# A change to a kernel

A Trainium2 kernel in Tile for eight cores. Each change is traced through the code before it is run; then its result is given, and at the end why.

## The inputs

From the reference program:

~~~python
kernel_name = 'mk_audio_tower_d1_tok_audfeat768_r4_4eade9'
~~~

The reference program's inputs, by name, type and shape, before any split over the cores:

~~~text
x: bfloat16 [128, 125, 192]
L0_tok_gamma: bfloat16 [192]
L0_tok_beta: bfloat16 [192]
L0_tok_w: bfloat16 [192]
L0_tok_b: bfloat16 [1]
L0_attn_w_qkv: bfloat16 [192, 2304]
L0_attn_w_out: bfloat16 [768, 192]
L0_attn_b_out: bfloat16 [192]
L0_ffn_shared_gate: bfloat16 [192, 384]
L0_ffn_shared_up: bfloat16 [192, 384]
L0_ffn_shared_down: bfloat16 [384, 192]
L0_ffn_routed_gate: bfloat16 [3, 192, 384]
L0_ffn_routed_up: bfloat16 [3, 192, 384]
L0_ffn_routed_down: bfloat16 [3, 384, 192]
L0_ffn_router_w: bfloat16 [192, 3]
L0_ffn_routing_bias: bfloat16 [3]
~~~

## The kernel

This version passes the check below. Parts that the changes do not touch are left out, as marked.

~~~python
import numpy as np
import ml_dtypes
from contextlib import ExitStack
import concourse.bass as bass
import concourse.tile as tile
from concourse import mybir
BF = mybir.dt.bfloat16
F32 = mybir.dt.float32
I32 = mybir.dt.int32
ACT = mybir.ActivationFunctionType
ALU = mybir.AluOpType
AX = mybir.AxisListType
ET = mybir.EngineType
NB, NT, KP, D = 16, 125, 87, 192
H, DH, E, I = 12, 64, 3, 384
HP = H // 2
INNER = H * DH
BS = [4, 4, 4, 4]
NG = len(BS)
OB = [sum(BS[:g]) for g in range(NG)]
MB = max(BS)
PM = 116
def gt(g):
    return BS[g] * KP
def nch(g):
    return -(-gt(g) // PM)
def cn(g):
    return -(-gt(g) // nch(g))
def c0(g, c):
    return min(c * cn(g), gt(g) - cn(g))
EPS = 1e-5
BIG = 1e26
TAB = "exp_and_others"
TAB0 = "natural_log_exp_and_others"
def input_shard_spec():
    return {"x": (("core_a", "core_b", "hbm"), None, None)}
def kernel(tc, ins, outs):
    nc = tc.nc
# ... lines 39 to 46 left out
    with ExitStack() as es:
        cp = es.enter_context(tc.sbuf_pool(name="const", bufs=1))
        wk = es.enter_context(tc.sbuf_pool(name="work", bufs=2))
        pp = es.enter_context(tc.psum_pool(name="ps", bufs=8))
        es.enter_context(tc.manual_schedule(engines={ET.PE, ET.Activation, ET.DVE, ET.Pool}))
        TT = nc.vector.tensor_tensor
        STT = nc.vector.scalar_tensor_tensor
        TS = nc.vector.tensor_scalar
        MM = nc.tensor.matmul
        def ps(dtype=F32):
            return pp.tile([128, 512 if dtype == F32 else 1024], dtype, name="bank", tag="bank")
        dma = nc.sync.dma_start
        cb = cp.tile([128, 128 + KP], BF, name="cb")
        tri = cp.tile([128, NT], F32, name="tri")
        x_sb = cp.tile([128, NB, D], BF, name="x_sb")
        gb = cp.tile([128, 3, D], BF, name="gb")
        b0 = cp.tile([128, 1], BF, name="b0")
        xv = x[:, :, :].rearrange("b n d -> n b d")
        def load_x(g):
            dma(out=x_sb[:NT, OB[g]:OB[g] + BS[g], :], in_=xv[:, OB[g]:OB[g] + BS[g], :])
        hb = BS[0] // 2
        dma(out=x_sb[:NT, 0:hb, :], in_=xv[:, 0:hb, :])
        dma(out=x_sb[:NT, hb:BS[0], :], in_=xv[:, hb:BS[0], :])
        dma(out=gb[:, 0, :], in_=ins["L0_tok_gamma"][:].partition_broadcast(128))
        dma(out=gb[:, 1, :], in_=ins["L0_tok_w"][:].partition_broadcast(128))
        dma(out=cb[:, :], in_=cb_d[:, :])
        dma(out=tri[:, :], in_=tri_d[:, :])
        dma(out=gb[:, 2, :], in_=ins["L0_tok_beta"][:].partition_broadcast(128))
        dma(out=b0[:, :], in_=ins["L0_tok_b"][:].partition_broadcast(128))
        load_x(1)
        wqkv = cp.tile([128, 2, 3 * INNER], BF, name="wqkv")
        dma(out=wqkv[:, 0, :], in_=ins["L0_attn_w_qkv"][0:128, :])
        dma(out=wqkv[64:128, 1, :], in_=ins["L0_attn_w_qkv"][128:192, :])
# ... lines 80 to 82 left out
        iota = cb[:, 128:128 + KP]
        dma(out=x_sb[NT:NT + 1, :, :], in_=ins["L0_attn_b_out"][:].partition_broadcast(NB).unsqueeze(0))
        wo = cp.tile([128, HP, D], BF, name="wo")
        dma(out=wo[:, :, :], in_=ins["L0_attn_w_out"][:, :].rearrange("(a p) d -> p a d", p=128))
        rw = cp.tile([128, 3, E], BF, name="rw")
        rwd = ins["L0_ffn_router_w"]
        dma(out=rw[:, 0, :], in_=rwd[0:128, :])
        dma(out=rw[0:64, 1, :], in_=rwd[128:192, :])
        dma(out=rw[64:128, 1, :], in_=rwd[0:64, :])
        dma(out=rw[:, 2, :], in_=rwd[64:192, :])
        rb = cp.tile([128, E], BF, name="rb")
        dma(out=rb[:, :], in_=ins["L0_ffn_routing_bias"][:].partition_broadcast(128))
        wgu = cp.tile([128, 2, 2, 4, I], BF, name="wgu")
        for j, nm in enumerate(("gate", "up")):
            s = ins["L0_ffn_shared_" + nm]
            r = ins["L0_ffn_routed_" + nm]
            dma(out=wgu[:, 0, j, 0, :], in_=s[0:128, :])
            dma(out=wgu[0:64, 1, j, 0, :], in_=s[128:192, :])
            dma(out=wgu[:, 0, j, 1:4, :], in_=r[:, 0:128, :].rearrange("e k i -> k e i"))
            dma(out=wgu[0:64, 1, j, 1:4, :], in_=r[:, 128:192, :].rearrange("e k i -> k e i"))
        wd = cp.tile([128, 4, 3, D], BF, name="wd")
        dma(out=wd[:, 0, :, :], in_=ins["L0_ffn_shared_down"][:, :].rearrange("(a p) d -> p a d", p=128))
        dma(out=wd[:, 1:4, :, :].rearrange("p e a d -> p (e a) d"),
            in_=ins["L0_ffn_routed_down"][:, :, :].rearrange("e (a p) d -> p (e a) d", p=128))
        ones = cp.tile([128, 1], BF, name="ones")
        P = cp.tile([128, NB, 2 * PM + KP], BF, name="P")
        V1 = [cp.tile([128, MB, H, DH + 1], BF, name=f"V{i}") for i in range(2)]
        zz = cp.tile([128, NB, H], F32, name="zz")
        am = cp.tile([128, 4], F32, name="am")
        fl = cp.tile([128, 1], F32, name="fl")
        epst = cp.tile([128, 1], F32, name="epst")
        nc.gpsimd.memset(epst[:, :], EPS)
        mhalf = cp.tile([128, MB], F32, name="mhalf")
        nmr = cp.tile([128, NB], F32, name="nmr")
        nc.gpsimd.memset(mhalf[:, :], -0.5)
        nc.gpsimd.memset(P[96:128, 0:BS[0], PM:PM + KP], 1.0)
        nc.vector.memset(wqkv[0:64, 1, :], 0.0)
        nc.vector.memset(V1[0][:, :, :, DH:], 1.0)
        warm = cp.tile([128, 512], BF, name="warm")
        nc.vector.memset(warm[:, :], 0.0)
        nc.gpsimd.memset(P[96:128, OB[1]:OB[2], PM:PM + KP], 1.0)
        nc.gpsimd.memset(V1[1][:, :, :, DH:], 1.0)
        nc.gpsimd.memset(ones[:, :], 1.0)
        nc.gpsimd.memset(fl[:, :], 0.0)
        nc.gpsimd.memset(P[:, 0:OB[1], PM + KP:], 0.0)
        nc.gpsimd.memset(P[96:128, OB[2]:, PM:PM + KP], 1.0)
        last = range(OB[NG - 1], NB)
        P3 = cp.tile([128, 3, 7 * KP], BF, name="P3")
        def fills():
            nc.gpsimd.memset(P[:, :, 0:PM], 0.0)
            nc.gpsimd.memset(P[:, OB[1]:, PM + KP:], 0.0)
            nc.gpsimd.memset(P3[:, :, 0:3 * KP], 0.0)
            nc.gpsimd.memset(P3[:, :, 4 * KP:], 0.0)
            nc.gpsimd.memset(P3[96:128, :, 3 * KP:4 * KP], 1.0)
            nc.gpsimd.memset(wgu[64:128, 1, :, :, :].bitcast(F32), 0.0)
        nc.scalar.preload_act_table_set(TAB0)
        gw = cp.tile([128, D], F32, name="gw")
        junk = cp.tile([128, 2, D], F32, name="junk")
        bw = cp.tile([128, D], F32, name="bw")
        gj = cp.tile([128, D], F32, name="gj")
        gsum = cp.tile([128, 1], F32, name="gsum")
        bsum = cp.tile([128, 1], F32, name="bsum")
        csum = cp.tile([128, 1], F32, name="csum")
        xn = cp.tile([128, NB, D], BF, name="xn")
        rank = cp.tile([128, NB], F32, name="rank")
        sc = cp.tile([128, NB], F32, name="sc")
        rstd = cp.tile([128, NB], F32, name="rstd")
        mv = cp.tile([128, NB, 2], F32, name="mv")
        G = [dict() for _ in range(NG)]
        MC = max(nch(g) for g in range(NG))
# ... lines 153 to 156 left out
        due = {}
        def defer(d, f):
            due.setdefault(ticks[0] + d, []).append(f)
        def run(fs):
            for f in fs:
                ticks[0] += 1
                for q in due.pop(ticks[0], []):
                    q()
                f()
        def chain(fs, first=1, per=1):
            for i, f in enumerate(fs):
                defer(first + i // per, f)
        def flush():
            while due:
                ticks[0] += 1
                for q in due.pop(ticks[0], []):
                    q()
        def sel_a(g, per=1):
# ... lines 175 to 178 left out
            dot = wk.tile([128, MB], F32, name="dot")
            st = wk.tile([128, MB, 6], F32, name="st")
            t = wk.tile([128, 6, MB], F32, name="tsm")
            ib = wk.tile([128, MB], I32, name="ib")
            s3 = wk.tile([128, 3, MB], BF, name="s3")
# ... lines 184 to 186 left out
            def bn(i):
                nc.vector.bn_stats(out=st[:n, i, :], in_=x_sb[:n, bs[i], :])
            def ag(i):
                nc.vector.bn_aggr(out=mv[:n, bs[i], :], in_=st[:n, i, :])
# ... lines 191 to 196 left out
            def sq():
                TT(out=y2, in0=y, in1=y, op=ALU.mult)
            def vy():
                STT(out=a, in0=var, scalar=EPS, in1=y2, op0=ALU.add, op1=ALU.mult)
            def wf():
                TS(out=a, in0=a, scalar1=-0.5, scalar2=1.5, op0=ALU.mult, op1=ALU.add)
            def yw():
                TT(out=y, in0=y, in1=a, op=ALU.mult)
# ... lines 205 to 244 left out
            B = lambda i: (lambda: bn(i))
            A = lambda i: (lambda: ag(i))
            T = lambda i: (lambda: dt(i))
# ... lines 248 to 262 left out
        def sel_b(g):
            bs = range(OB[g], OB[g] + BS[g])
            n = NT
            s3 = G[g]["s3"]
            if g == 0:
                sr = [ps() for _ in bs]
                row = lambda i: sr[i][:n, 0:n]
            else:
                sr = [ps() for _ in range(-(-BS[g] // 4))]
                row = lambda i: sr[i // 4][:n, (i % 4) * n:(i % 4 + 1) * n]
            for i, b in enumerate(bs):
                for k in range(3):
                    MM(row(i), lhsT=s3[:n, k, i:i + 1].to_broadcast([n, n]), rhs=ident[:n, :n], start=(k == 0), stop=(k == 2))
            jk = wk.tile([128, 2, NT], BF, name="jk")
            def rk(b, i):
                STT(out=jk[:n, i % 2], in0=row(i), scalar=sc[:n, b:b + 1], in1=tri[:n],
                    op0=ALU.subtract, op1=ALU.is_gt, accum_out=rank[:n, b:b + 1])
            def oh(b):
                TS(out=P[:n, b, PM:PM + KP], in0=iota[:n], scalar1=rank[:n, b:b + 1], scalar2=None, op0=ALU.is_equal)
                if g == NG - 1 and b - OB[g] < 3:
                    nc.gpsimd.tensor_copy(out=P3[:n, b - OB[g], 3 * KP:4 * KP], in_=P[:n, b, PM:PM + KP])
            for i, b in enumerate(bs):
                rk(b, i)
                if i > 0:
                    oh(b - 1)
            oh(bs[-1])
        def sel_c(g):
            n = NT
            T = gt(g)
            G[g]["xnT"] = xnT = wk.tile([128, 2, MB * KP], BF, name="xnT")
            for k in range(2):
                gx = ps()
                for i in range(BS[g]):
                    b = OB[g] + i
                    MM(gx[:, i * KP:(i + 1) * KP], lhsT=xn[:n, b, k * 64:k * 64 + 128], rhs=P[:n, b, PM:PM + KP],
                       start=True, stop=True)
                if k == 0 or g > 0:
                    nc.scalar.copy(out=xnT[:, k, 0:T], in_=gx[:, 0:T])
                else:
                    nc.vector.tensor_copy(out=xnT[:, k, 0:T], in_=gx[:, 0:T])
        def alloc_qkv(g):
            G[g]["qT"] = wk.tile([128, HP, MB * KP], BF, name="qT")
            G[g]["kT"] = wk.tile([128, HP, MB * KP], BF, name="kT")
            G[g]["oT"] = wk.tile([128, HP, MB * KP], BF, name="oT", bufs=3)
        def qk_unit(g, p):
            xnT = G[g]["xnT"]
            T = gt(g)
# ... lines 310 to 331 left out
        def at_r(g, u, mx=False):
            qT, kT = G[g]["qT"], G[g]["kT"]
            b, hf = divmod(u, 2)
            bs = slice(b * KP, (b + 1) * KP)
            w = 3 * KP
            def scores(T, a, bb, start):
                for j in range(3):
                    for par in range(2):
                        r = slice(par * 64, par * 64 + 64)
                        MM(T[par][:KP, j * KP:(j + 1) * KP], lhsT=a[r, hf * 3 + j, bs], rhs=bb[r, hf * 3 + j, bs],
                           start=start, stop=True, skip_group_check=not start)
            if mx:
                S = [ps(), ps()]
                scores(S, qT, kT, True)
                nm = wk.tile([128, 2, 3], BF, name="nm", bufs=1)
                for par in range(2):
                    nc.vector.tensor_reduce(out=nm[:KP, par], in_=S[par][:KP, 0:w].rearrange("p (j m) -> p j m", j=3),
                                            axis=AX.X, op=ALU.max, negate=True)
            T = [ps(), ps()]
            if mx:
                for par in range(2):
                    for j in range(3):
                        MM(T[par][:KP, j * KP:(j + 1) * KP], lhsT=nm[:KP, par, j:j + 1].to_broadcast([KP, KP]),
                           rhs=ident[:KP, :KP], start=(j == 0), stop=False, skip_group_check=True)
            scores(T, kT, qT, not mx)
            at = wk.tile([128, 2, w], BF, name="at", bufs=4)
            for par in range(2):
                nc.scalar.activation(out=at[:KP, par, :], in_=T[par][:KP, 0:w], func=ACT.Exp, scale=DH ** -0.5)
            G[g]["at", u] = at
        def at_c(g, u):
            at = G[g]["at", u]
            b, hf = divmod(u, 2)
            O = ps()
            for j in range(3):
                for par in range(2):
                    i = 2 * j + par
                    MM(O[:KP, i * (DH + 1):(i + 1) * (DH + 1)], lhsT=at[:KP, par, j * KP:(j + 1) * KP],
                       rhs=V1[g % 2][:KP, b, hf * 6 + i, :], start=True, stop=True)
            if hf == 0:
                G[g]["o", b] = wk.tile([128, H, DH], BF, name="o", bufs=3)
            Ov = O[:KP, 0:6 * (DH + 1)].rearrange("p (h d) -> p h d", h=6)
            hs = slice(hf * 6, hf * 6 + 6)
            z = zz[:KP, OB[g] + b, hs]
            nc.vector.reciprocal(out=z, in_=Ov[:, :, DH])
            ob = G[g]["o", b]
            defer(1, lambda: TT(out=ob[:KP, hs, :], in0=Ov[:, :, 0:DH], in1=z.unsqueeze(2).to_broadcast([KP, 6, DH]), op=ALU.mult))
        def at_x(g, b):
            o = G[g]["o", b]
            tp = ps(BF)
            for p in range(HP):
                nc.tensor.transpose(tp[:, p * 88:p * 88 + KP], in_=o[:KP, 2 * p:2 * p + 2, :].rearrange("p h d -> p (h d)"),
                                    identity=ident[:KP, :KP])
            nc.scalar.copy(out=G[g]["oT"][:, :, b * KP:(b + 1) * KP], in_=tp[:, 0:HP * 88].rearrange("p (a n) -> p a n", a=HP)[:, :, 0:KP])
        def alloc_ffn(g):
            G[g]["h"] = wk.tile([128, MC, D], F32, name="h", bufs=3)
            G[g]["hn"] = wk.tile([128, MC, 2 * D], BF, name="hn")
            G[g]["hnT"] = wk.tile([128, 3, MB * KP], BF, name="hnT")
            G[g]["lp"] = None
        def wout(g, c):
            n = cn(g)
            hp = ps()
            hs = hp[:n, 0:D]
            if g == NG - 1 and c < 2:
                bl = list(range((2 * n - 1) // KP + 1))
                pl = lambda b: P3[:NT + 1, b, 3 * KP - b * KP + c:3 * KP - b * KP + c + 2 * (n - 1) + 1:2]
                ol = lambda p: G[g]["oT"][:, p, c:c + 2 * (n - 1) + 1:2]
            else:
                t0 = c0(g, c)
                bl = list(range(t0 // KP, (t0 + n - 1) // KP + 1))
                pl = lambda b: P[:NT + 1, OB[g] + b, PM + t0 - b * KP:PM + t0 - b * KP + n]
                ol = lambda p: G[g]["oT"][:, p, t0:t0 + n]
            for i, b in enumerate(bl):
                MM(hs, lhsT=pl(b), rhs=x_sb[:NT + 1, OB[g] + b, :], start=(i == 0), stop=False)
            for p in range(HP):
                MM(hs, lhsT=ol(p), rhs=wo[:, p, :], start=False, stop=(p == HP - 1))
            st = wk.tile([128, 6], F32, name="st2")
            nc.vector.bn_stats(out=st[:n, :], in_=hs)
            nc.scalar.copy(out=G[g]["h"][:n, c, :], in_=hs)
            m2 = wk.tile([128, 4], F32, name="m2", bufs=4)
            def stat():
                nc.vector.bn_aggr(out=m2[:n, 0:2], in_=st[:n, :])
                rsqrt(m2[:n, 2:3], m2[:n, 1:2], m2[:n, 3:4])
                if g == NG - 1:
                    nc.gpsimd.tensor_scalar(out=m2[:n, 3:4], in0=m2[:n, 0:1], scalar1=m2[:n, 2:3], scalar2=-1.0,
                                            op0=ALU.mult, op1=ALU.mult)
            G[g]["m2", c] = m2
            if g == NG - 1:
                stat()
                chain([lambda: None, lambda: None, lambda: ln_a(g, c), lambda: ln_b(g, c)])
            else:
                chain([stat, lambda: None, lambda: None, lambda: ln_a(g, c), lambda: ln_b(g, c)])
        def ln_a(g, c):
            n = cn(g)
            h, m2 = G[g]["h"], G[g]["m2", c]
            hf = wk.tile([128, D], F32, name="hf", bufs=3)
# ... lines 427 to 432 left out
        def ln_b(g, c):
            n = cn(g)
            hn, hf = G[g]["hn"], G[g]["hf", c]
            (nc.vector if g == NG - 1 else nc.gpsimd).tensor_tensor(out=hn[:n, c, D:], in0=hf[:n], in1=hn[:n, c, 0:D], op=ALU.subtract)
        def tr(g, c):
            n = cn(g)
            hn, hnT = G[g]["hn"], G[g]["hnT"]
            tp = ps(BF)
            for k in range(3):
                nc.tensor.transpose(tp[:, k * PM:k * PM + n], in_=hn[:n, c, k * 128:(k + 1) * 128], identity=ident[:n, :n])
            nc.scalar.copy(out=hnT[:, :, c0(g, c):c0(g, c) + n], in_=tp[:, 0:3 * PM].rearrange("p (k n) -> p k n", k=3)[:, :, 0:n])
        def router(g):
            n = cn(g)
            NCH = nch(g)
            hnT = G[g]["hnT"]
            lp = ps()
            for c in range(NCH):
                for k in range(3):
                    MM(lp[:n, c * E:(c + 1) * E], lhsT=hnT[:, k, c0(g, c):c0(g, c) + n], rhs=rw[:, k, :],
                       start=(k == 0), stop=(k == 2))
            r = wk.tile([128, 4, MC, E], F32, name="r")[:, :, 0:NCH, :]
            m = wk.tile([128, 2, MC, 1], F32, name="m")[:, :, 0:NCH, :]
            TT(out=r[:n, 0], in0=lp[:n, 0:NCH * E].rearrange("p (c e) -> p c e", c=NCH),
               in1=rb[:n].unsqueeze(1).to_broadcast([n, NCH, E]), op=ALU.add)
            nc.scalar.activation(out=r[:n, 1], in_=r[:n, 0], func=ACT.Exp, scale=-1.0)
            G[g]["cw"] = cw = wk.tile([128, MC, E], F32, name="cw")[:, 0:NCH, :]
            kp = r[:n, 2]
            chain([
                lambda: TS(out=r[:n, 1], in0=r[:n, 1], scalar1=1.0, scalar2=None, op0=ALU.add),
                lambda: nc.vector.reciprocal(out=r[:n, 0], in_=r[:n, 1]),
                lambda: nc.vector.tensor_reduce(out=m[:n, 0], in_=r[:n, 0], axis=AX.X, op=ALU.min),
                lambda: TT(out=r[:n, 1], in0=r[:n, 0], in1=m[:n, 0].to_broadcast([n, NCH, E]), op=ALU.not_equal),
                lambda: TT(out=m[:n, 1], in0=r[:n, 1, :, 1:2], in1=r[:n, 1, :, 2:3], op=ALU.mult),
                lambda: (TS(out=kp[:, :, 0:1], in0=m[:n, 1], scalar1=-1.0, scalar2=1.0, op0=ALU.mult, op1=ALU.add),
                         STT(out=kp[:, :, 1:2], in0=m[:n, 1], scalar=1.0, in1=r[:n, 1, :, 2:3], op0=ALU.add, op1=ALU.subtract),
                         nc.vector.tensor_copy(out=kp[:, :, 2:3], in_=r[:n, 1, :, 2:3])),
                lambda: TT(out=r[:n, 1], in0=kp, in1=r[:n, 0], op=ALU.mult),
                lambda: nc.vector.tensor_reduce(out=m[:n, 0], in_=r[:n, 1], axis=AX.X, op=ALU.add),
                lambda: nc.vector.reciprocal(out=m[:n, 1], in_=m[:n, 0]),
                lambda: TS(out=r[:n, 3], in0=r[:n, 1], scalar1=0.5, scalar2=None, op0=ALU.mult),
                lambda: TT(out=cw[:n], in0=r[:n, 3], in1=m[:n, 1].to_broadcast([n, NCH, E]), op=ALU.mult)], per=2 if g == NG - 1 else 1)
        def gu_units(g):
            G[g]["hT"] = hT = wk.tile([128, 4, 3, MB * KP], BF, name="hT")
            T = gt(g)
            hnT = G[g]["hnT"]
            def unit(e, it):
                q = []
                for j in range(2):
                    q.append(ps())
                    for k in range(2):
                        MM(q[j][:, 0:T], lhsT=wgu[:, k, j, e, it * 128:(it + 1) * 128], rhs=hnT[:, k, 0:T],
                           start=(k == 0), stop=(k == 1))
                th = wk.tile([128, 4 * PM], F32, name="th", bufs=3)
                sg = wk.tile([128, 4 * PM], BF, name="sg", bufs=3)
                nc.scalar.activation(out=th[:, 0:T], in_=q[0][:, 0:T], func=ACT.Tanh, scale=0.5)
                if g == NG - 1:
                    pool = 2 if it == 0 and e < 3 else 1
                else:
                    pool = (0, 2, 1)[it] if e == 3 else (0, 2, 2)[it]
                if g == NG - 2 and 3 * e + it >= 7:
                    pool = min(pool, 1)
                if pool:
                    us = wk.tile([128, 4 * PM], BF, name="us", bufs=3)
                    nc.scalar.copy(out=us[:, 0:T], in_=q[1][:, 0:T])
                def fin():
                    if pool == 2:
                        nc.gpsimd.tensor_tensor(out=hT[:, e, it, 0:T], in0=us[:, 0:T], in1=sg[:, 0:T], op=ALU.mult)
                    elif pool:
                        TT(out=hT[:, e, it, 0:T], in0=us[:, 0:T], in1=sg[:, 0:T], op=ALU.mult)
                    else:
                        TT(out=hT[:, e, it, 0:T], in0=q[1][:, 0:T], in1=sg[:, 0:T], op=ALU.mult)
                defer(1, lambda: STT(out=sg[:, 0:T], in0=th[:, 0:T], scalar=1.0, in1=q[0][:, 0:T], op0=ALU.add, op1=ALU.mult))
                defer(2, fin)
            return [lambda e=e, it=it: unit(e, it) for e in range(4) for it in range(3)]
        def dn_units(g):
            hT, h, cw = G[g]["hT"], G[g]["h"], G[g]["cw"]
            n = cn(g)
            y = wk.tile([128, MC, D + 2], BF, name="y")
            def unit(c):
                dn = [ps(), ps()]
                for e in range(4):
                    for it in range(3):
                        MM(dn[e // 2][:n, (e % 2) * D:(e % 2 + 1) * D], lhsT=hT[:, e, it, c0(g, c):c0(g, c) + n],
                           rhs=wd[:, e, it, :], start=(it == 0), stop=(it == 2))
                a = wk.tile([128, D], F32, name="a", bufs=4)
                def acc(e):
                    STT(out=(y[:n, c, 0:D] if e == 3 else a[:n]), in0=dn[e // 2][:n, (e % 2) * D:(e % 2 + 1) * D],
                        scalar=(cw[:n, c, e - 1:e] if e else 0.5), in1=(a[:n] if e else h[:n, c, :]),
                        op0=ALU.mult, op1=ALU.add)
                if g == NG - 2:
                    nc.scalar.activation(out=a[:n], in_=dn[0][:n, 0:D], func=ACT.Copy, scale=0.5)
                    defer(1, lambda: nc.gpsimd.tensor_tensor(out=a[:n], in0=a[:n], in1=h[:n, c, :], op=ALU.add))
                    for e in range(1, 4):
                        defer(e + 1, lambda e=e: acc(e))
                    return
                acc(0)
                for e in range(1, 4):
                    defer(e, lambda e=e: acc(e))
            us = [lambda c=c: unit(c) for c in range(nch(g))]
            return us + [lambda: defer(4, lambda: send(g, y))]
        ov = out[:, :, :].rearrange("b k d -> (b k) d").rearrange("(r t) d -> t r d", r=8)
        def store(g, c, ev):
            s = c * cn(g) - c0(g, c)
            t0 = OB[g] * KP + c0(g, c)
            dma(out=ov[t0 + s:t0 + cn(g)], in_=ev[s:cn(g), :, 0:D])
        def send(g, y):
            ev = [wk.tile([128, 8, D + 2], BF, name=f"ev{c}") for c in range(nch(g))]
            es2 = ExitStack()
            cc = es2.enter_context(tc.collective(replica_groups=[list(range(8))],
                                                 shared_outs=[e[:cn(g), :, 0:D] for e in ev], sems=1))
            (recv,) = cc.sems
            inc = 0
            for c in range(nch(g)):
                inc += cc.remote_dma_broadcast_einops(ev[c][:cn(g), :, 0:D], y[:cn(g), c, 0:D], remote_sem=recv,
                                                      repeat="R p f -> S p R f")
            def rest():
                cc.wait_inc(recv, inc, acquire=[e[:cn(g), :, 0:D] for e in ev])
                es2.close()
                for c in range(nch(g)):
                    store(g, c, ev[c])
            defer(7 if g == NG - 2 else 8, rest)
        def finish(g):
            h, hnT = G[g]["h"], G[g]["hnT"]
            n = cn(g)
            W = [2 * n, n]
            hf = wk.tile([128, 4, 3, MB * KP], BF, name="hT")[:, :, :, :].rearrange("p e i t -> p (e i t)")
            hx = [hf[:, 0:24 * n].rearrange("p (f t) -> p f t", f=12), hf[:, 24 * n:36 * n].rearrange("p (f t) -> p f t", f=12)]
            ys = [wk.tile([128, 2 * D], BF, name="y0", bufs=1), wk.tile([128, D + 2], BF, name="y1", bufs=1)]
            ev = [wk.tile([128, 8, 2 * D], BF, name="evl0", bufs=1), wk.tile([128, 8, D + 2], BF, name="evl1", bufs=1)]
            G[g]["ev"] = ev[1]
            a = [wk.tile([128, D], F32, name=f"al{c}", bufs=1) for c in range(3)]
            stacks = [ExitStack(), ExitStack()]
            cc = {}
            op = {}
            ov2 = out[:, :, :].rearrange("b k d -> (b k) d").rearrange("(r t) d -> r t d", r=8)
            t0 = OB[g] * KP
            def glu(i, f0, nf, pool):
                w = W[i]
                q = [ps(), ps()]
                for j in range(2):
                    for m in range(nf):
                        e, it = divmod(f0 + m, 3)
                        for k in range(2):
                            MM(q[j][:, m * w:(m + 1) * w], lhsT=wgu[:, k, j, e, it * 128:(it + 1) * 128],
                               rhs=hnT[:, k, i * 2 * n:i * 2 * n + w], start=(k == 0), stop=(k == 1))
                w *= nf
                th = wk.tile([128, 4 * PM], F32, name="th", bufs=3)[:, 0:w]
                sg = wk.tile([128, 4 * PM], BF, name="sg", bufs=3)[:, 0:w]
                us = wk.tile([128, 4 * PM], BF, name="us", bufs=3)[:, 0:w]
                nc.scalar.activation(out=th, in_=q[0][:, 0:w], func=ACT.Tanh, scale=0.5)
                nc.scalar.copy(out=us, in_=q[1][:, 0:w])
                ho = hx[i][:, f0:f0 + nf, :].rearrange("p f w -> p (f w)")
                defer(1, lambda: STT(out=sg, in0=th, scalar=1.0, in1=q[0][:, 0:w], op0=ALU.add, op1=ALU.mult))
                defer(2, lambda: (nc.gpsimd if pool else nc.vector).tensor_tensor(out=ho, in0=us, in1=sg, op=ALU.mult))
            def down(e, c, its=(0, 1, 2), pool=False):
                dn = op[e, c] = op[e, c] if (e, c) in op else ps()
                i, cs = (0, slice(c * n, (c + 1) * n)) if c < 2 else (1, slice(0, n))
                for it in its:
                    MM(dn[:n, 0:D], lhsT=hx[i][:, 3 * e + it, cs], rhs=wd[:, e, it, :], start=(it == 0), stop=(it == 2))
                if its[-1] < 2:
                    return
                w = G[g]["cw"][:n, c, e - 1:e] if e else 0.5
                r = a[c][:n] if e else h[:n, c, :]
                o = a[c][:n] if e < 3 else ys[i][:n, (c % 2) * D:(c % 2 + 1) * D]
                if pool:
                    t = wk.tile([128, D], F32, name="td", bufs=2)
                    nc.scalar.activation(out=t[:n], in_=dn[:n, 0:D], func=ACT.Copy, scale=w)
                    defer(1, lambda: nc.gpsimd.tensor_tensor(out=o, in0=t[:n], in1=r, op=ALU.add))
                else:
                    STT(out=o, in0=dn[:n, 0:D], scalar=w, in1=r, op0=ALU.mult, op1=ALU.add)
            def flag():
                zf = zz[:KP].rearrange("p b h -> p (b h)")
                nc.vector.tensor_reduce(out=am[:KP, 0:1], in_=zf, axis=AX.X, op=ALU.max)
                nc.vector.tensor_reduce(out=am[:KP, 1:2], in_=zf, axis=AX.X, op=ALU.min)
                chain([lambda: (TS(out=am[:KP, 2:3], in0=am[:KP, 0:1], scalar1=BIG, scalar2=None, op0=ALU.is_lt),
                                TS(out=am[:KP, 3:4], in0=am[:KP, 1:2], scalar1=1.0 / BIG, scalar2=None, op0=ALU.is_gt)),
                       lambda: TT(out=am[:KP, 2:3], in0=am[:KP, 2:3], in1=am[:KP, 3:4], op=ALU.mult),
                       lambda: TS(out=fl[:KP], in0=am[:KP, 2:3], scalar1=-1.0, scalar2=1.0, op0=ALU.mult, op1=ALU.add),
                       lambda: nc.vector.tensor_copy(out=ys[1][:PM, D:], in_=fl[:PM].to_broadcast([PM, 2]))])
            def enter(i):
                cc[i] = stacks[i].enter_context(tc.collective(replica_groups=[list(range(8))], shared_outs=[ev[i][:n]], sems=1))
            def send(i):
                cc[i, 0] = cc[i].remote_dma_broadcast_einops(ev[i][:n], ys[i][:n, :], remote_sem=cc[i].sems[0], repeat="R p f -> S p R f")
            def recv(i):
                cc[i].wait_inc(cc[i].sems[0], cc[i, 0], acquire=[ev[i][:n]])
                stacks[i].close()
                if i == 0:
                    dma(out=ov2[:, t0:t0 + 2 * n, :].rearrange("r (p c) d -> p r (c d)", c=2), in_=ev[0][:n, :, :])
                else:
                    dma(out=ov2[:, t0 + 2 * n:t0 + 3 * n, :].rearrange("r p d -> p r d"), in_=ev[1][:n, :, 0:D])
            A = [lambda f=f: glu(0, 2 * f, 2, f < 2) for f in range(6)]
            B = [lambda e=e: glu(1, 3 * e, 3, False) for e in range(4)]
            dA = [[lambda e=e, c=c: down(e, c, pool=(e == 0 or (e == 1 and c == 0))) for c in range(2)] for e in range(4)]
            dB = [lambda e=e: down(e, 2, pool=e == 0) for e in range(3)]
            dB += [lambda: down(3, 2, (0, 1)), lambda: down(3, 2, (2,))]
            return A, B, dA, dB, flag, enter, send, recv
        def att(g, mx=False):
            nu = 2 * BS[g]
            def step(u):
                if u % 2 == 1 and u >= 3:
                    at_x(g, u // 2 - 1)
                if u == 6 and g < NG - 1:
                    wout(g, 0)
                at_c(g, u)
                if u + 2 < nu:
                    at_r(g, u + 2, mx)
            return [lambda u=u: step(u) for u in range(nu)]
        def post(g):
            ws = [lambda c=c: wout(g, c) for c in range(0 if g == NG - 1 else 1, nch(g))]
            return [lambda: at_x(g, BS[g] - 1)] + ws + [lambda c=c: tr(g, c) for c in range(nch(g))] + ([lambda: router(g)] if g < NG - 1 else [])
        def merge(a, b, ins=(), at=()):
            na, nb = len(a), len(b)
            r = []
            i = k = 0
            for j in range(nb + 1):
                while k < len(ins) and at[k] <= j:
                    r.append(ins[k])
                    k += 1
                while i < na and (2 * i + 1) * nb <= 2 * j * na:
                    r.append(a[i])
                    i += 1
                if j < nb:
                    r.append(b[j])
            return r + a[i:] + list(ins[k:])
        wp = ps()
        for _ in range(17):
            MM(wp[:, :], lhsT=warm[:, 0:128], rhs=warm[:, :], start=True, stop=True)
        sel_a(0)
        sel_b(0)
        sel_c(0)
        q0 = qkv_units(0)
        run([lambda: sel_a(1, 2)] + q0[:7] + [lambda: None, lambda: sel_b(1)] + q0[7:] + [lambda: sel_c(1), fills])
        nop = lambda: None
        run([lambda: at_r(0, 0), lambda: at_r(0, 1)])
        gu = dn = []
        L = [[], [1, 2, 4, 5, 7, 9, 11], [1, 2, 4, 5, 7, 9, 11], [1, 2, 3, 4, 5, 6, 7]]
        for g in range(NG):
            alloc_ffn(g)
            pre = [lambda: sel_a(g + 2, 2 if g == 0 else 1)] if g + 2 < NG else []
# ... lines 672 to 678 left out
            gu = gu_units(g - 1) if g > 0 else []
            late = []
            if g == NG - 1:
                gu, late = gu[:7], gu[7:]
            if g == 0:
                Q = qk[:8] + sel[:1] + qk[8:] + [nop] + sel[1:]
            else:
                Q = dn[:1] + qk[:1] + dn[1:2] + qk[1:2] + dn[2:] + qk[2:] + gu[:6] + sel[:1] + gu[6:10] + sel[1:] + gu[10:]
            nxt = [lambda: at_r(g + 1, 0), lambda: at_r(g + 1, 1)] if g + 1 < NG else []
            run(pre + merge(att(g), Q, post(g - 1) if g > 0 else (), L[g]) + nxt)
            dn = dn_units(g - 1) if 0 < g < NG - 1 else []
        gl = NG - 1
        R = lambda: router(gl)
        W = [lambda c=c: wout(gl, c) for c in range(3)]
        Tr = [lambda c=c: tr(gl, c) for c in range(3)]
        A, B, dA, dB, flag, enter, lsend, recv = finish(gl)
        run(late[:1] + [lambda: at_x(gl, BS[gl] - 1)] + W[:2] + late[1:3] + Tr[:1] + [flag] + late[3:4] + Tr[1:2] + W[2:] + late[4:])
        dl = dn_units(gl - 1)
        run(A[:2] + dl[:1] + A[2:3] + dl[1:2] + Tr[2:] + dl[2:] + [R] + A[3:4] + dA[0] + A[4:6] + dA[1]
            + B[:1] + dA[2] + [lambda: enter(0)] + B[1:2] + dA[3] + [lambda: lsend(0)] + B[2:3] + dB[:1] + B[3:] + dB[1:2]
            + [lambda: recv(0)] + dB[2:4] + [lambda: enter(1)] + dB[4:] + [lambda: lsend(1), lambda: recv(1)])
        flush()
        bp = ps()
        n = cn(gl)
        MM(bp[:1, 0:8], lhsT=ones[:n, 0:1], rhs=G[gl]["ev"][:n, :, D:D + 1].rearrange("p r o -> p (r o)"), start=True, stop=True)
        bad = cp.tile([1, 1], mybir.dt.int32, name="bad")
        nbf = cp.tile([1, 1], F32, name="nbf")
        nc.vector.tensor_reduce(out=nbf[:], in_=bp[:1, 0:8], axis=AX.X, op=ALU.add)
        nc.vector.tensor_copy(out=bad[:], in_=nbf[:])
        nbad = nc.values_load(bad[:1, :1], min_val=0, max_val=8 * 128)
        def fb_att(g):
            alloc_ffn(g)
            return [lambda: at_r(g, 0, True), lambda: at_r(g, 1, True)] + att(g, True) + [nop, nop] + sum([[f, nop, nop] for f in post(g) + ([lambda: router(g)] if g == NG - 1 else [])], [nop] * 6)
        with tc.If(nbad > 0):
            for g in range(NG):
                sel_c(g)
                for stage in (qkv_units, fb_att):
                    run(stage(g))
                    flush()
                if g < NG - 1:
                    run(gu_units(g))
                    flush()
                    run(dn_units(g))
                else:
                    A, B, dA, dB, flag, enter, lsend, recv = finish(g)
                    run([flag] + A + [nop] * 3 + sum(dA, []) + [nop, lambda: enter(0), lambda: lsend(0), lambda: recv(0)])
                    run(B + [nop] * 3 + dB + [nop, lambda: enter(1), lambda: lsend(1), lambda: recv(1)])
                flush()
~~~

## The check

Each version is built for the chip and then run in the instruction-level simulator with its race detector on. The run must end, and the outputs must be finite and agree with the reference within bounds. A version can fail by a data race, a semaphore race, a deadlock, NaN or inf, wrong values, a read of memory that it has not written, or a refusal by the build. The simulator fills memory that was never written with NaN and refuses most reads of bytes that still belong to an earlier tile. Tile gives a tile its slot at its first write; tiles of one tag take their slots in the order in which the code first writes them, while other ready work may be reordered; a deadlock over slots is found when the kernel is built. The race detector takes semaphore waits and drains, with what follows from them, as order. Queue order serves between TensorE's matmuls and transposes, except in the row-tile case below; on another engine it does not order a compute instruction's write after an earlier compute instruction's read, whatever the distance. It also counts as data races, when nothing orders them, two engines on one PSUM bank and 32-partition quadrant, reads included; two matmuls from different row tiles of one tiling mode into one bank and quadrant; and two Pool instructions in which different Q7 cores both read or both write the same 16 partitions, the cores being counted from each operand's start partition. A wait on an engine's compute instruction covers its earlier compute instructions. Most reads of SBUF or PSUM bytes last written under another tensor's name are refused, padding included.

## Change 1, to the kernel above

~~~diff
--- before.py
+++ after.py
@@ -20,6 +20,8 @@
 OB = [sum(BS[:g]) for g in range(NG)]
 MB = max(BS)
 PM = 116
+PL, PR = 2 * KP, 145
+PAIR = (2, 3)
 def gt(g):
     return BS[g] * KP
 def nch(g):
@@ -105,7 +107,7 @@
         dma(out=wd[:, 1:4, :, :].rearrange("p e a d -> p (e a) d"),
             in_=ins["L0_ffn_routed_down"][:, :, :].rearrange("e (a p) d -> p (e a) d", p=128))
         ones = cp.tile([128, 1], BF, name="ones")
-        P = cp.tile([128, NB, 2 * PM + KP], BF, name="P")
+        P = cp.tile([128, NB, PL + KP + PR], BF, name="P")
         V1 = [cp.tile([128, MB, H, DH + 1], BF, name=f"V{i}") for i in range(2)]
         zz = cp.tile([128, NB, H], F32, name="zz")
         am = cp.tile([128, 4], F32, name="am")
@@ -115,25 +117,20 @@
         mhalf = cp.tile([128, MB], F32, name="mhalf")
         nmr = cp.tile([128, NB], F32, name="nmr")
         nc.gpsimd.memset(mhalf[:, :], -0.5)
-        nc.gpsimd.memset(P[96:128, 0:BS[0], PM:PM + KP], 1.0)
+        nc.gpsimd.memset(P[96:128, 0:BS[0], PL:PL + KP], 1.0)
         nc.vector.memset(wqkv[0:64, 1, :], 0.0)
         nc.vector.memset(V1[0][:, :, :, DH:], 1.0)
         warm = cp.tile([128, 512], BF, name="warm")
         nc.vector.memset(warm[:, :], 0.0)
-        nc.gpsimd.memset(P[96:128, OB[1]:OB[2], PM:PM + KP], 1.0)
+        nc.gpsimd.memset(P[96:128, OB[1]:OB[2], PL:PL + KP], 1.0)
         nc.gpsimd.memset(V1[1][:, :, :, DH:], 1.0)
         nc.gpsimd.memset(ones[:, :], 1.0)
         nc.gpsimd.memset(fl[:, :], 0.0)
-        nc.gpsimd.memset(P[:, 0:OB[1], PM + KP:], 0.0)
-        nc.gpsimd.memset(P[96:128, OB[2]:, PM:PM + KP], 1.0)
-        last = range(OB[NG - 1], NB)
-        P3 = cp.tile([128, 3, 7 * KP], BF, name="P3")
+        nc.gpsimd.memset(P[:, 0:OB[1], PL + KP:], 0.0)
+        nc.gpsimd.memset(P[96:128, OB[2]:, PL:PL + KP], 1.0)
         def fills():
-            nc.gpsimd.memset(P[:, :, 0:PM], 0.0)
-            nc.gpsimd.memset(P[:, OB[1]:, PM + KP:], 0.0)
-            nc.gpsimd.memset(P3[:, :, 0:3 * KP], 0.0)
-            nc.gpsimd.memset(P3[:, :, 4 * KP:], 0.0)
-            nc.gpsimd.memset(P3[96:128, :, 3 * KP:4 * KP], 1.0)
+            nc.gpsimd.memset(P[:, :, 0:PL], 0.0)
+            nc.gpsimd.memset(P[:, OB[1]:, PL + KP:], 0.0)
             nc.gpsimd.memset(wgu[64:128, 1, :, :, :].bitcast(F32), 0.0)
         nc.scalar.preload_act_table_set(TAB0)
         gw = cp.tile([128, D], F32, name="gw")
@@ -278,9 +275,7 @@
                 STT(out=jk[:n, i % 2], in0=row(i), scalar=sc[:n, b:b + 1], in1=tri[:n],
                     op0=ALU.subtract, op1=ALU.is_gt, accum_out=rank[:n, b:b + 1])
             def oh(b):
-                TS(out=P[:n, b, PM:PM + KP], in0=iota[:n], scalar1=rank[:n, b:b + 1], scalar2=None, op0=ALU.is_equal)
-                if g == NG - 1 and b - OB[g] < 3:
-                    nc.gpsimd.tensor_copy(out=P3[:n, b - OB[g], 3 * KP:4 * KP], in_=P[:n, b, PM:PM + KP])
+                TS(out=P[:n, b, PL:PL + KP], in0=iota[:n], scalar1=rank[:n, b:b + 1], scalar2=None, op0=ALU.is_equal)
             for i, b in enumerate(bs):
                 rk(b, i)
                 if i > 0:
@@ -294,7 +289,7 @@
                 gx = ps()
                 for i in range(BS[g]):
                     b = OB[g] + i
-                    MM(gx[:, i * KP:(i + 1) * KP], lhsT=xn[:n, b, k * 64:k * 64 + 128], rhs=P[:n, b, PM:PM + KP],
+                    MM(gx[:, i * KP:(i + 1) * KP], lhsT=xn[:n, b, k * 64:k * 64 + 128], rhs=P[:n, b, PL:PL + KP],
                        start=True, stop=True)
                 if k == 0 or g > 0:
                     nc.scalar.copy(out=xnT[:, k, 0:T], in_=gx[:, 0:T])
@@ -391,14 +386,14 @@
             n = cn(g)
             hp = ps()
             hs = hp[:n, 0:D]
-            if g == NG - 1 and c < 2:
+            if g in PAIR and c < 2:
                 bl = list(range((2 * n - 1) // KP + 1))
-                pl = lambda b: P3[:NT + 1, b, 3 * KP - b * KP + c:3 * KP - b * KP + c + 2 * (n - 1) + 1:2]
+                pl = lambda b: P[:NT + 1, OB[g] + b, PL - b * KP + c:PL - b * KP + c + 2 * (n - 1) + 1:2]
                 ol = lambda p: G[g]["oT"][:, p, c:c + 2 * (n - 1) + 1:2]
             else:
                 t0 = c0(g, c)
                 bl = list(range(t0 // KP, (t0 + n - 1) // KP + 1))
-                pl = lambda b: P[:NT + 1, OB[g] + b, PM + t0 - b * KP:PM + t0 - b * KP + n]
+                pl = lambda b: P[:NT + 1, OB[g] + b, PL + t0 - b * KP:PL + t0 - b * KP + n]
                 ol = lambda p: G[g]["oT"][:, p, t0:t0 + n]
             for i, b in enumerate(bl):
                 MM(hs, lhsT=pl(b), rhs=x_sb[:NT + 1, OB[g] + b, :], start=(i == 0), stop=False)
@@ -507,7 +502,12 @@
         def dn_units(g):
             hT, h, cw = G[g]["hT"], G[g]["h"], G[g]["cw"]
             n = cn(g)
-            y = wk.tile([128, MC, D + 2], BF, name="y")
+            if g in PAIR:
+                ys = cm[0].ys[g]
+                yo = lambda c: ys[c // 2][:n, (c % 2) * D:(c % 2 + 1) * D]
+            else:
+                y = wk.tile([128, MC, D + 2], BF, name="y")
+                yo = lambda c: y[:n, c, 0:D]
             def unit(c):
                 dn = [ps(), ps()]
                 for e in range(4):
@@ -516,27 +516,31 @@
                            rhs=wd[:, e, it, :], start=(it == 0), stop=(it == 2))
                 a = wk.tile([128, D], F32, name="a", bufs=4)
                 def acc(e):
-                    STT(out=(y[:n, c, 0:D] if e == 3 else a[:n]), in0=dn[e // 2][:n, (e % 2) * D:(e % 2 + 1) * D],
+                    STT(out=(yo(c) if e == 3 else a[:n]), in0=dn[e // 2][:n, (e % 2) * D:(e % 2 + 1) * D],
                         scalar=(cw[:n, c, e - 1:e] if e else 0.5), in1=(a[:n] if e else h[:n, c, :]),
                         op0=ALU.mult, op1=ALU.add)
                 if g == NG - 2:
-                    nc.scalar.activation(out=a[:n], in_=dn[0][:n, 0:D], func=ACT.Copy, scale=0.5)
-                    defer(1, lambda: nc.gpsimd.tensor_tensor(out=a[:n], in0=a[:n], in1=h[:n, c, :], op=ALU.add))
-                    for e in range(1, 4):
-                        defer(e + 1, lambda e=e: acc(e))
+                    ts = [wk.tile([128, D], F32, name="td", bufs=4) for _ in range(2)]
+                    for e in range(2):
+                        nc.scalar.activation(out=ts[e][:n], in_=dn[0][:n, e * D:(e + 1) * D], func=ACT.Copy,
+                                             scale=cw[:n, c, 0:1] if e else 0.5)
+                    defer(1, lambda: nc.gpsimd.tensor_tensor(out=a[:n], in0=ts[0][:n], in1=h[:n, c, :], op=ALU.add))
+                    defer(2, lambda: nc.gpsimd.tensor_tensor(out=a[:n], in0=a[:n], in1=ts[1][:n], op=ALU.add))
+                    defer(3, lambda: acc(2))
+                    defer(4, lambda: acc(3))
                     return
                 acc(0)
                 for e in range(1, 4):
                     defer(e, lambda e=e: acc(e))
             us = [lambda c=c: unit(c) for c in range(nch(g))]
-            return us + [lambda: defer(4, lambda: send(g, y))]
+            return us if g in PAIR else us + [lambda: defer(4, lambda: send(g, y))]
         ov = out[:, :, :].rearrange("b k d -> (b k) d").rearrange("(r t) d -> t r d", r=8)
         def store(g, c, ev):
             s = c * cn(g) - c0(g, c)
             t0 = OB[g] * KP + c0(g, c)
             dma(out=ov[t0 + s:t0 + cn(g)], in_=ev[s:cn(g), :, 0:D])
         def send(g, y):
-            ev = [wk.tile([128, 8, D + 2], BF, name=f"ev{c}") for c in range(nch(g))]
+            ev = [wk.tile([128, 8, D + 2], BF, name=f"ev{c}", bufs=1) for c in range(nch(g))]
             es2 = ExitStack()
             cc = es2.enter_context(tc.collective(replica_groups=[list(range(8))],
                                                  shared_outs=[e[:cn(g), :, 0:D] for e in ev], sems=1))
@@ -550,22 +554,47 @@
                 es2.close()
                 for c in range(nch(g)):
                     store(g, c, ev[c])
-            defer(7 if g == NG - 2 else 8, rest)
+            defer(8, rest)
+        class Comm:
+            def __init__(self, gs):
+                self.gs = gs
+                self.ys = {g: [wk.tile([128, 2 * D], BF, name="yp0"), wk.tile([128, D + 2], BF, name="yp1")] for g in gs}
+                self.ev = {g: [wk.tile([128, 8, 2 * D], BF, name="evp0"), wk.tile([128, 8, D + 2], BF, name="evp1")] for g in gs}
+                self.n = cn(gs[0])
+                self.stack = ExitStack()
+                self.inc = {}
+            def enter(self):
+                self.cc = self.stack.enter_context(tc.collective(
+                    replica_groups=[list(range(8))], shared_outs=[e[:self.n] for g in self.gs for e in self.ev[g]],
+                    sems=2 * len(self.gs)))
+            def sem(self, g, i):
+                return self.cc.sems[2 * self.gs.index(g) + i]
+            def send(self, g, i):
+                self.inc[g, i] = self.cc.remote_dma_broadcast_einops(
+                    self.ev[g][i][:self.n], self.ys[g][i][:self.n, :], remote_sem=self.sem(g, i), repeat="R p f -> S p R f")
+            def recv(self, g, i):
+                n = self.n
+                self.cc.wait_inc(self.sem(g, i), self.inc[g, i], acquire=[self.ev[g][i][:n]])
+                if (g, i) == (self.gs[-1], 1):
+                    self.stack.close()
+                t0 = OB[g] * KP
+                o = out[:, :, :].rearrange("b k d -> (b k) d").rearrange("(r t) d -> r t d", r=8)
+                if i == 0:
+                    dma(out=o[:, t0:t0 + 2 * n, :].rearrange("r (p c) d -> p r (c d)", c=2), in_=self.ev[g][0][:n, :, :])
+                else:
+                    dma(out=o[:, t0 + 2 * n:t0 + 3 * n, :].rearrange("r p d -> p r d"), in_=self.ev[g][1][:n, :, 0:D])
+            def steps(self, g):
+                return [lambda: self.send(g, 0), lambda: self.send(g, 1), lambda: self.recv(g, 0), lambda: self.recv(g, 1)]
+        cm = [None]
         def finish(g):
             h, hnT = G[g]["h"], G[g]["hnT"]
             n = cn(g)
             W = [2 * n, n]
             hf = wk.tile([128, 4, 3, MB * KP], BF, name="hT")[:, :, :, :].rearrange("p e i t -> p (e i t)")
             hx = [hf[:, 0:24 * n].rearrange("p (f t) -> p f t", f=12), hf[:, 24 * n:36 * n].rearrange("p (f t) -> p f t", f=12)]
-            ys = [wk.tile([128, 2 * D], BF, name="y0", bufs=1), wk.tile([128, D + 2], BF, name="y1", bufs=1)]
-            ev = [wk.tile([128, 8, 2 * D], BF, name="evl0", bufs=1), wk.tile([128, 8, D + 2], BF, name="evl1", bufs=1)]
-            G[g]["ev"] = ev[1]
+            ys = cm[0].ys[g]
             a = [wk.tile([128, D], F32, name=f"al{c}", bufs=1) for c in range(3)]
-            stacks = [ExitStack(), ExitStack()]
-            cc = {}
             op = {}
-            ov2 = out[:, :, :].rearrange("b k d -> (b k) d").rearrange("(r t) d -> r t d", r=8)
-            t0 = OB[g] * KP
             def glu(i, f0, nf, pool):
                 w = W[i]
                 q = [ps(), ps()]
@@ -595,7 +624,7 @@
                 r = a[c][:n] if e else h[:n, c, :]
                 o = a[c][:n] if e < 3 else ys[i][:n, (c % 2) * D:(c % 2 + 1) * D]
                 if pool:
-                    t = wk.tile([128, D], F32, name="td", bufs=2)
+                    t = wk.tile([128, D], F32, name="td", bufs=4)
                     nc.scalar.activation(out=t[:n], in_=dn[:n, 0:D], func=ACT.Copy, scale=w)
                     defer(1, lambda: nc.gpsimd.tensor_tensor(out=o, in0=t[:n], in1=r, op=ALU.add))
                 else:
@@ -609,37 +638,26 @@
                        lambda: TT(out=am[:KP, 2:3], in0=am[:KP, 2:3], in1=am[:KP, 3:4], op=ALU.mult),
                        lambda: TS(out=fl[:KP], in0=am[:KP, 2:3], scalar1=-1.0, scalar2=1.0, op0=ALU.mult, op1=ALU.add),
                        lambda: nc.vector.tensor_copy(out=ys[1][:PM, D:], in_=fl[:PM].to_broadcast([PM, 2]))])
-            def enter(i):
-                cc[i] = stacks[i].enter_context(tc.collective(replica_groups=[list(range(8))], shared_outs=[ev[i][:n]], sems=1))
-            def send(i):
-                cc[i, 0] = cc[i].remote_dma_broadcast_einops(ev[i][:n], ys[i][:n, :], remote_sem=cc[i].sems[0], repeat="R p f -> S p R f")
-            def recv(i):
-                cc[i].wait_inc(cc[i].sems[0], cc[i, 0], acquire=[ev[i][:n]])
-                stacks[i].close()
-                if i == 0:
-                    dma(out=ov2[:, t0:t0 + 2 * n, :].rearrange("r (p c) d -> p r (c d)", c=2), in_=ev[0][:n, :, :])
-                else:
-                    dma(out=ov2[:, t0 + 2 * n:t0 + 3 * n, :].rearrange("r p d -> p r d"), in_=ev[1][:n, :, 0:D])
-            A = [lambda f=f: glu(0, 2 * f, 2, f < 2) for f in range(6)]
+            A = [lambda f=f: glu(0, 2 * f, 2, False) for f in range(6)]
             B = [lambda e=e: glu(1, 3 * e, 3, False) for e in range(4)]
             dA = [[lambda e=e, c=c: down(e, c, pool=(e == 0 or (e == 1 and c == 0))) for c in range(2)] for e in range(4)]
-            dB = [lambda e=e: down(e, 2, pool=e == 0) for e in range(3)]
+            dB = [lambda e=e: down(e, 2, pool=False) for e in range(3)]
             dB += [lambda: down(3, 2, (0, 1)), lambda: down(3, 2, (2,))]
-            return A, B, dA, dB, flag, enter, send, recv
+            return A, B, dA, dB, flag
         def att(g, mx=False):
             nu = 2 * BS[g]
             def step(u):
                 if u % 2 == 1 and u >= 3:
                     at_x(g, u // 2 - 1)
-                if u == 6 and g < NG - 1:
+                if u == 6 and g not in PAIR:
                     wout(g, 0)
                 at_c(g, u)
                 if u + 2 < nu:
                     at_r(g, u + 2, mx)
             return [lambda u=u: step(u) for u in range(nu)]
         def post(g):
-            ws = [lambda c=c: wout(g, c) for c in range(0 if g == NG - 1 else 1, nch(g))]
-            return [lambda: at_x(g, BS[g] - 1)] + ws + [lambda c=c: tr(g, c) for c in range(nch(g))] + ([lambda: router(g)] if g < NG - 1 else [])
+            ws = [lambda c=c: wout(g, c) for c in range(nch(g))]
+            return ws[:g in PAIR] + [lambda: at_x(g, BS[g] - 1)] + ws[1:] + [lambda c=c: tr(g, c) for c in range(nch(g))] + [lambda: router(g)]
         def merge(a, b, ins=(), at=()):
             na, nb = len(a), len(b)
             r = []
@@ -665,7 +683,7 @@
         nop = lambda: None
         run([lambda: at_r(0, 0), lambda: at_r(0, 1)])
         gu = dn = []
-        L = [[], [1, 2, 4, 5, 7, 9, 11], [1, 2, 4, 5, 7, 9, 11], [1, 2, 3, 4, 5, 6, 7]]
+        L = [[], [1, 2, 4, 5, 7, 9, 11], [1, 2, 4, 5, 7, 9, 11], [0, 1, 1, 2, 3, 4, 5, 7]]
         for g in range(NG):
             alloc_ffn(g)
             pre = [lambda: sel_a(g + 2, 2 if g == 0 else 1)] if g + 2 < NG else []
@@ -691,16 +709,17 @@
         R = lambda: router(gl)
         W = [lambda c=c: wout(gl, c) for c in range(3)]
         Tr = [lambda c=c: tr(gl, c) for c in range(3)]
-        A, B, dA, dB, flag, enter, lsend, recv = finish(gl)
-        run(late[:1] + [lambda: at_x(gl, BS[gl] - 1)] + W[:2] + late[1:3] + Tr[:1] + [flag] + late[3:4] + Tr[1:2] + W[2:] + late[4:])
+        cm[0] = cc = Comm((gl - 1, gl))
+        A, B, dA, dB, flag = finish(gl)
+        run(late[:1] + [lambda: at_x(gl, BS[gl] - 1)] + W[:2] + late[1:3] + [cc.enter] + Tr[:1] + [flag] + late[3:4] + Tr[1:2] + W[2:] + late[4:])
         dl = dn_units(gl - 1)
-        run(A[:2] + dl[:1] + A[2:3] + dl[1:2] + Tr[2:] + dl[2:] + [R] + A[3:4] + dA[0] + A[4:6] + dA[1]
-            + B[:1] + dA[2] + [lambda: enter(0)] + B[1:2] + dA[3] + [lambda: lsend(0)] + B[2:3] + dB[:1] + B[3:] + dB[1:2]
-            + [lambda: recv(0)] + dB[2:4] + [lambda: enter(1)] + dB[4:] + [lambda: lsend(1), lambda: recv(1)])
+        s2, s3 = cc.steps(gl - 1), cc.steps(gl)
+        run(A[:2] + dl[:1] + A[2:3] + dl[1:2] + Tr[2:] + dl[2:] + [R] + A[3:4] + dA[0] + A[4:5] + s2[:1] + A[5:6] + s2[1:2] + dA[1]
+            + B[:1] + dA[2] + s2[2:] + B[1:2] + dA[3] + s3[:1] + B[2:3] + dB[:1] + B[3:] + dB[1:] + s3[1:])
         flush()
         bp = ps()
         n = cn(gl)
-        MM(bp[:1, 0:8], lhsT=ones[:n, 0:1], rhs=G[gl]["ev"][:n, :, D:D + 1].rearrange("p r o -> p (r o)"), start=True, stop=True)
+        MM(bp[:1, 0:8], lhsT=ones[:n, 0:1], rhs=cc.ev[gl][1][:n, :, D:D + 1].rearrange("p r o -> p (r o)"), start=True, stop=True)
         bad = cp.tile([1, 1], mybir.dt.int32, name="bad")
         nbf = cp.tile([1, 1], F32, name="nbf")
         nc.vector.tensor_reduce(out=nbf[:], in_=bp[:1, 0:8], axis=AX.X, op=ALU.add)
@@ -708,19 +727,24 @@
         nbad = nc.values_load(bad[:1, :1], min_val=0, max_val=8 * 128)
         def fb_att(g):
             alloc_ffn(g)
-            return [lambda: at_r(g, 0, True), lambda: at_r(g, 1, True)] + att(g, True) + [nop, nop] + sum([[f, nop, nop] for f in post(g) + ([lambda: router(g)] if g == NG - 1 else [])], [nop] * 6)
+            return [lambda: at_r(g, 0, True), lambda: at_r(g, 1, True)] + att(g, True) + [nop, nop] + sum([[f, nop, nop] for f in post(g)], [nop] * 6)
         with tc.If(nbad > 0):
             for g in range(NG):
                 sel_c(g)
                 for stage in (qkv_units, fb_att):
                     run(stage(g))
                     flush()
+                if g in PAIR:
+                    cm[0] = Comm((g,))
                 if g < NG - 1:
                     run(gu_units(g))
                     flush()
                     run(dn_units(g))
                 else:
-                    A, B, dA, dB, flag, enter, lsend, recv = finish(g)
-                    run([flag] + A + [nop] * 3 + sum(dA, []) + [nop, lambda: enter(0), lambda: lsend(0), lambda: recv(0)])
-                    run(B + [nop] * 3 + dB + [nop, lambda: enter(1), lambda: lsend(1), lambda: recv(1)])
+                    A, B, dA, dB, flag = finish(g)
+                    run([flag] + A + [nop] * 3 + sum(dA, []))
+                    flush()
+                    run(B + [nop] * 3 + dB)
                 flush()
+                if g in PAIR:
+                    run([cm[0].enter] + cm[0].steps(g))
~~~

### Trace

1. The diff, in order.
   - `PL, PR = 174, 145` and `PAIR = (2, 3)` are new.
   - `P` widens from 319 to 406 columns. Its memsets move from `PM` to `PL`, and `P3` with its fills and copies goes.
   - `oh` and `sel_c` use `PL`. `wout` takes the stride-2 form for groups 2 and 3, from `P`.
   - `dn_units` writes pair groups into `cm[0].ys[g]` through `yo`. Group 2 gets two `td` tiles per unit and no `send`.
   - `send`: the `ev{c}` tags go to `bufs=1`, and `rest` is always deferred 8.
   - `Comm` is new: tags `yp0`, `yp1`, `evp0`, `evp1`, one collective, two semaphores per group.
   - `finish` takes `ys` from `Comm`, loses its own collectives, uses `td` with `bufs=4`, and some Pool work moves to VectorE.
   - `att`, `post` and `L[3]` move `wout(2, 0)` and put the router in `post` for every group.
   - The final schedule, the `bp` operand and the fallback follow.

2. Do the windows of `P` stay inside 406 columns?
   - Here `gt = 348`, `nch = 3`, `cn = 116`.
   - Pair form: `bl` is 0..2 since 231 // 87 = 2. For b=0, c=1 the last index is 174 + 1 + 230 = 405. For b=2, c=0 the first is 0.
   - Plain form: t0=0 reads 174..289 and 87..202. t0=116 reads 203..318 and 116..231. t0=232 reads 232..347 and 145..260.
   - Everything is inside.

3. Who fills `P`?
   - Columns 0..173 of all batches come from `nc.gpsimd.memset(P[:, :, 0:PL], 0.0)`. Columns 261..405 come from the early memset for batches 0..3 and from `fills` for the rest.
   - The middle window gets rows 0..124 from `oh`. Row 125 keeps the 1.0 of the `P[96:128, ...]` memsets, the last of which covers `OB[2]:`, so groups 2 and 3.
   - `fills` is emitted before any `wout`. Row 125 is therefore 1 only in the middle window, which adds the output bias once per token.

4. Is `oT` ready for the early `wout(2, 0)`?
   - `post(2)` is `ws[:True]`, then `at_x(2, 3)`, two `wout`, three `tr` and the router: 8 entries, matching the 8 numbers of `L[3]`.
   - `wout(2, 0)` reads token columns 0..230, which lie in batches 0..2. `at_x(2, 2)` is emitted at u=7 of `att(2)`, before it.
   - `post(0)` and `post(1)` have 7 entries, matching `L[1]` and `L[2]`. `at_x(3, 2)` likewise precedes `W[:2]`.

5. Does group 2 keep its token order?
   - Chunk 0 holds even tokens and chunk 1 odd ones. `tr` puts chunk c at columns 116c, and the router and `hT` use the same columns.
   - `yo(0)` and `yo(1)` are the two halves of `yp0`. `recv` stores them as `"r (p c) d -> p r (c d)"`, row t0 + 2p + c. Chunk 2 goes to t0 + 232.
   - The values agree.

6. Are the new `dn_units` operands legal and on time?
   - `scale=cw[:n, c, 0:1]` is a per-partition ACTIVATE scale, a form the Trainium skill allows. The two Pool adds read SBUF only: `ts`, `h` and `a`.
   - `ts[0]` is read at +1, `ts[1]` at +2; acc(2) and acc(3) follow at +3 and +4. The sum is h + 0.5·e0 + cw0·e1, then the last two terms.
   - `dn[0]` is read only by ScalarE, `dn[1]` only by VectorE.
   - Router 2's chain takes 11 ticks. It starts in the g=3 run, and the whole `late` run precedes `dl[0]`, so `cw` is traced first.

7. Are `yp0` and `yp1` complete before the sends, in trace order?
   - `dl[1]` is followed by `Tr[2]`, `dl[2]`, `R`, `A[3]`, so its acc(3) falls at `A[3]`. `dl[2]` is followed by `R`, `A[3]` and two of `dA[0]`, so its acc(3) falls before `A[4]`.
   - `s2[:1]` comes after `A[4]`, `s2[1:2]` after `A[5]`. Both pass for columns 0..D-1.
   - For group 3, `dA[3]` writes `ys[0]` by immediate STT before `s3[:1]`, and `dB` ends with the STT into `ys[1]` before `s3[1:]`.

8. Are all the bytes that `Comm.send` reads written?
   - The tile is `wk.tile([128, D + 2], BF, name="yp1")`, so 194 columns. The send reads `self.ys[g][i][:self.n, :]`, which for i=1 is columns 0..193 of rows 0..115.
   - Group 3: columns 0..191 come from `down(3, 2)`. Columns 192..193 come from `flag`, `ys[1][:PM, D:]`, with `PM = n = 116`. Complete.
   - Group 2: the writer is `acc(3)` through `yo(2)` = `ys[1][:n, 0:D]`, columns 0..191.
   - `flag` binds `ys = cm[0].ys[g]` inside `finish(g)`, and `finish` is called only with g=3, in the main path and in the fallback. No printed memset names `yp1`.
   - Columns 192..193 of group 2's `yp1` therefore have no writer.

9. Could something else have supplied those bytes?
   - The tag `yp1` is new, and in the main path only groups 2 and 3 allocate it, with 2 slots. Group 2's slot has no earlier tenant of that tag, and its first writes in columns 0..191 do not touch the pad.
   - The left-out functions run through selection, QKV and normalisation. In the main path `Comm` is built only after the group loop, so none of the ones traced before it could have been handed this tile.
   - The removed `send(g, y)` path sent `y[:cn(g), c, 0:D]`, which excluded the pad. The old `lsend` sent whole tiles, but only for the group whose pad `flag` fills. Moving group 2 onto the whole-tile send loses that exclusion.
   - `recv` stores only `0:D` for i=1, so the pad never reaches `out`, but the DMA has already read it.
   - `send(2, 1)` runs unconditionally in the main path: 116 rows by 2 columns of NaN fill are read by the broadcast.

10. The remaining places.
   - The collective has `sems=4`, indices 0..3, one per (g, i), each with its own `inc`. No two sends share a semaphore.
   - `ev{c}` with one slot: group 0's stores are traced well before group 1's send.
   - Group 1's `rest` comes about 12 ticks after its last `dn` entry, inside the g=3 run, before `cc.enter`.
   - Space: `P` +2784, `P3` −3654, `Comm` 20808 against 10404 removed, `ev` −9312, `td` +1536, a net of about +1.7 KiB. The total cannot be formed from the printed lines.
   - The fallback's `Comm((2,))` repeats the unwritten pad.

11. Weighing. Steps 2 to 7 close, and the collective in step 10 shows no printed fault. Step 8 does not depend on schedule: `send(2, 1)` reads two columns of `yp1` that nothing writes, on every run and every core. The values are NaN in the simulator, but the first event is the read itself, and no output takes them. The forecast is a refused read of unwritten memory at group 2's second broadcast.

Verdict before the run: it reads memory that it has not written, or goes out of bounds (chance of passing: 5 in 100).

### Result

The version read memory that it had not written, or went out of bounds.

~~~text
concourse.bass_interp.WorkerFailure: Worker process crashed during simulation: 4 (exit code 1), 8 (exit code 1)
Worker 4 raised RuntimeError: Attempt to read data for sbuf tensor yp1_2471 (id: 274) accessed memory that's partially uninitialized
(The other workers' errors are in this exception's `raised`, and on stderr.)
~~~

## Trying a fix

Step 8 found this fault: the tensor `yp1_2471` in the message of worker 4 is a `yp1` tile, and group 2's has no writer for columns 192 and 193, which `self.ys[g][i][:self.n, :]` reads. The same gap in the fallback's `Comm((2,))` has to be filled too.

~~~diff
--- before.py
+++ after.py
@@ -562,4 +562,7 @@
                 self.ev = {g: [wk.tile([128, 8, 2 * D], BF, name="evp0"), wk.tile([128, 8, D + 2], BF, name="evp1")] for g in gs}
                 self.n = cn(gs[0])
+                for g in gs:
+                    if g < NG - 1:
+                        nc.vector.memset(self.ys[g][1][:self.n, D:], 0.0)
                 self.stack = ExitStack()
                 self.inc = {}
~~~

The memset writes rows 0..115 of columns 192 and 193 in each group 2 tile, in the main path and in the fallback, before the send. It is the tile's first write, still ahead of group 3's, and no space is added. Group 3 keeps its flag. The remaining risk is a fault in the combined collective, or a space or race fault behind the refused read; steps 2 to 7 hold, so a pass is likely. Chance of passing: 82 in 100.

The patched version passed the check.

The run confirms that the write to columns 192 and 193 removes the refused read, and that nothing behind it fails the check; the patched version was not run on a chip. The patch cures the fault: the memory read is now written first. It costs one VectorE memset per group 2 `Comm`, and the two unused columns still travel. The word "still" in the paragraph before the run is wrong: in the main path of the unpatched code `flag` wrote group 3's `yp1` before any `acc(3)` wrote group 2's. The memset now puts group 2's first, which is harmless because the tag has two slots. The same line serves `Comm((2,))`, which no run tested alone.

## Why change 1 failed

The deciding rule, that memory may not be read before it is written, comes from the stated check. Before the change, group 2 went through the old `send(g, y)`, which sent `y[:cn(g), c, 0:D]` and so left the pad out.

On a chip the pad would carry stale bytes that nothing uses: `recv` stores `0:D`, and the `bp` matmul reads group 3's `ev` alone. Only the checker objects (not run on a chip).

The trace in hindsight. The forecast was right. Step 8 decided it, by setting the whole-tile send against the writers of group 2's tile; step 9 looked for other suppliers and named the old `0:D` exclusion. Recounted: 406 columns in step 2, 8 entries for `L[3]` in step 4, 11 chain ticks in step 6, and 20808 and 10404 bytes in step 10 all hold. Step 9 reasons around left-out functions from the point where `Comm` is built. Step 10 leaves the space total open, and the result shows that the build got through. The second site in step 10, "The fallback's `Comm((2,))` repeats the unwritten pad", is filled in the patched version by the same memset in `Comm.__init__`.

To carry over. When a group is moved onto a shared send that reads a whole tile, list the writer of each padding column for that group; a pad filled by a helper that runs for one group stays unwritten for the others.
